# A change to a kernel

A Trainium2 kernel in raw Bass. Each change is traced through the code before it is run; then its result is given, and at the end why.

## The inputs

From the reference program:

~~~python
kernel_name = 'mk_macaron_d1_jaxref_r2_2e8390'
~~~

The reference program's inputs, by name, type and shape:

~~~text
L0_attn_x: float32 [8, 2048, 512]
L0_attn_x_proj_w: float32 [96, 512]
L0_attn_x_proj_b: float32 [96]
L0_attn_dt_proj_w: float32 [512, 64]
L0_attn_dt_proj_b: float32 [512]
L0_attn_A_log: float32 [512, 16]
L0_ffn_W_r: float32 [512, 512]
L0_ffn_W_k: float32 [512, 512]
L0_ffn_W_v: float32 [512, 512]
L0_ffn_mu_r: float32 [512]
L0_ffn_mu_k: float32 [512]
~~~

## The kernel

This version passes the check below.

~~~python
from contextlib import ExitStack
import concourse.bass as bass
from concourse import mybir
F32 = mybir.dt.float32
ALU = mybir.AluOpType
ACT = mybir.ActivationFunctionType
P = 128
T = 512
TT = T // P
D = 512
DG = D // P
N = 16
RANK = 64
PROJ = RANK + 2 * N
EPS = 1e-5
RING = 4
BG = 1
H_DEEP = 3
DBX_DEEP = 3
W_DEEP = 2
PER_BATCH = 4
WEIGHTS_LOADED = 16 * 11
AHEAD = 1
SUM_LATER = 6
WEIGH_LATER = 6
BEGUN_LATER = 4
STORE_AT = 6
LOAD_AT = 6
LN_LATER = 11
PHASES = 4 * N
def some(piece, lag, *ks):
    return [(piece, k, lag) for k in ks]
ORDER = (some("K1", 0, 0, 1, 2, 3)
         + some("R1", 0, 0, 1, 2)
         + some("V1", 0, 0)
         + some("R1", 0, 3)
         + some("T2", 2, 0, 1, 2)
         + some("V1", 0, 1, 2)
         + some("T2", 2, 3)
         + some("V1", 0, 3)
         + some("K2", 2, 0, 1, 2, 3)
         + some("R2", 2, 0)
         + some("Z", 0, 0, 1, 2, 3)
         + some("R2", 2, 1)
         + some("P", 0, 0)
         + some("R2", 2, 2)
         + some("C", 0, 0)
         + some("D", 0, 0, 1, 2, 3)
         + some("V2", 2, 0)
         + some("R2", 2, 3)
         + some("T1", -1, 0)
         + some("V2", 2, 1)
         + some("T1", -1, 1, 2, 3)
         + some("V2", 2, 2, 3))
PE_COST = {"T": 0.5, "Z": 0.7, "C": 0.3, "V": 0.7, "D": 0.8}
PE_STEPS = {"T": 1, "Z": 1, "K": DG, "R": DG, "V": DG, "P": DG, "C": 1, "D": 1}
ACT_STEPS = {"T": 2, "Z": 1, "K": 2, "R": 1, "V": 0, "P": 2, "C": 1, "D": 1}
LATER = dict(T=0, Z=1, K=1, R=1, V=0, P=1, C=0, D=1, mix=1)
SOFTPLUS_LATER = 1
STATS_SLOT = 10
KIND = {"1": 0, "2": 1, "Z": 2}
LAGS = range(-1, 4)
SPLIT = 16
def tiles_on_vector(m):
    return 2 if m < SPLIT else 1
def tile_of(unit):
    m, q = divmod(unit, TT)
    return (0, 2, 1, 3)[q] if m < SPLIT else q
def on_vector(unit):
    return tile_of(unit) < tiles_on_vector(unit // TT)
SUMS, WEIGHED = (sum(on_vector(u) == own for u in range(4 * N)) for own in (True, False))
def read_of(unit):
    return sum(on_vector(u) == on_vector(unit) for u in range(unit + 1))
def timetable():
    pe, act, dve = ([[] for _ in range(PHASES)] for _ in range(3))
    pool = [[] for _ in range(N)]
    begun_at, filled_at, read_at, normed_at = {}, {}, {}, {}
    steps = [(lag, p, k, s) for p, k, lag in ORDER for s in range(PE_STEPS[p[0]])]
    costs = [PE_COST.get(p[0], 1.0) for _, p, _, _ in steps]
    for r, (lag, p, k, s) in enumerate(steps):
        phase = int(PHASES * sum(costs[:r]) / sum(costs))
        pe[phase].append((lag, p, k, s))
        begun_at.setdefault((p, k), lag * PHASES + phase)
        filled_at[p, k] = lag * PHASES + phase
    in_turn = sorted(filled_at, key=lambda piece: filled_at[piece] % PHASES)
    def place(table, at, *what, most=3):
        while len(table[at % PHASES]) >= most:
            at += 1
        table[at % PHASES].append((at // PHASES,) + what)
        return at
    def give_pool(at, what, k):
        slot = at // 4 + DBX_DEEP - 1
        pool[slot % N].append((slot // N, what, k, 0))
        return 4 * (slot - DBX_DEEP + 2) - 1
    for p, k in in_turn:
        at = filled_at[p, k] + LATER[p[0]]
        for s in range(ACT_STEPS[p[0]]):
            at = place(act, at + (p[0] == "K" and s >= 1), p, k, s)
        read_at[p, k] = at
        if (p, k) == ("D", DG - 1):
            at += SOFTPLUS_LATER
            act[at % PHASES].insert(0, (at // PHASES, "L", 0, 0))
    for p, k in in_turn:
        if p[0] == "T":
            for s in range(2):
                read_at[p, k] = place(dve, read_at[p, k] + LATER["mix"] * (s == 0), p, k, s)
        if p[0] == "V":
            at = place(dve, max(filled_at[p, k], read_at["R" + p[1], k]) + LATER["V"], p, k, 0)
            read_at[p, k] = give_pool(at, "A" + p[1], k)
    for kind, at in (("2", 2 * PHASES + LN_LATER), ("Z", read_at["V1", TT - 1] + 1), ("1", -PHASES + 4 * STATS_SLOT)):
        for s in range(TT + 1):
            if kind == "Z" and s < TT:
                at = read_at["V1", s] + 1
            at = place(dve, at, "S" + kind, 0, s)
        at = give_pool(at, "N" + kind, 0) + 2
        for s in range(TT):
            at = place(act, at, "N" + kind, 0, s, most=2)
        normed_at[kind] = at
    check_order(begun_at, filled_at, read_at, normed_at)
    return pe, act, dve, pool
def check_order(begun_at, filled_at, read_at, normed_at):
    for piece in ("T1", "T2", "Z"):
        kind = piece[-1]
        assert begun_at[piece, 0] > normed_at[kind], (piece, begun_at[piece, 0], normed_at[kind])
    for before, after, wrap in (("T2", "Z", 2), ("Z", "1", 1), ("T1", "2", -2)):
        gap = normed_at[after] - TT - filled_at[before, DG - 1] + wrap * PHASES
        assert gap > 0, (before, after, gap)
    for which in "12":
        assert begun_at["K" + which, 0] > max(read_at["T" + which, g] for g in range(DG)), ("K", which)
        assert begun_at["V" + which, 0] > max(read_at["K" + which, g] for g in range(DG)), ("V", which)
    assert begun_at["P", 0] > max(read_at["Z", g] for g in range(DG))
    assert filled_at["C", 0] > read_at["P", 0]
    flat = [(p, k) for p, k, _ in ORDER]
    for new, old in zip(flat, flat[-RING:] + flat[:-RING]):
        begun = begun_at[new] % PHASES
        read = filled_at[old] % PHASES + read_at[old] - filled_at[old]
        assert begun + PHASES * (filled_at[old] % PHASES > begun) >= read - 1, (new, old)
class Step:
    def __init__(self, i, chunks):
        self.i, self.chunks = i, chunks
    def has(self, lag):
        return 0 <= self.i - lag < self.chunks
    def due(self, entries):
        return [(p, k, s, self.i - lag) for lag, p, k, s in entries if self.has(lag)]
def bank_table(chunks):
    table = {}
    for i in range(-1, chunks + 3):
        for piece, k, lag in ORDER:
            if 0 <= i - lag < chunks:
                table[i - lag, piece, k] = len(table)
    return table
def macaron_kernel(nc, x, ident, wr_t, wk_t, wv_t, mu_r, mu_k, xp_t, xp_b, dt_t, dt_b, a_log, scratch, out):
    chunks = x.shape[0]
    fills = bank_table(chunks)
    pe_share, act_share, dve_share, pool_share = timetable()
    assert chunks % PER_BATCH == 0 and chunks >= 8
    with ExitStack() as ctx:
        def sb(name, shape):
            return ctx.enter_context(nc.sbuf_tensor(name, shape, F32))
        def ps(name, shape):
            return ctx.enter_context(nc.psum_tensor(name, shape, F32))
        def sem(name):
            return ctx.enter_context(nc.semaphore(name))
        eye = sb("eye", [P, P])
        w_r = sb("w_r", [P, DG, D])
        w_k = sb("w_k", [P, DG, D])
        w_v = sb("w_v", [P, DG, D])
        w_x = sb("w_x", [P, DG, PROJ])
        w_dt = sb("w_dt", [RANK + 1, D])
        b_x = sb("b_x", [PROJ, 1])
        mu = sb("mu", [P, 2, DG])
        one_mu = sb("one_mu", [P, 2, DG])
        neg_a = sb("neg_a", [P, DG, N])
        zero = sb("zero", [P, 2, DG])
        eps = sb("eps", [P, TT])
        minus_half = sb("minus_half", [P, TT])
        minus_one = sb("minus_one", [P, TT])
        ones = sb("ones", [P, DG])
        xs = sb("xs", [P, RING, TT, D])
        xn = sb("xn", [P, TT, D])
        mixed = sb("mixed", [P, 2, DG, T + 1])
        carry = sb("carry", [P, 2, 2, DG])
        key = sb("key", [P, DG, T])
        gate = sb("gate", [P, TT, D])
        z_t = sb("z_t", [P, DG, T])
        dt_r = sb("dt_r", [RANK + 1, T])
        bc_t = sb("bc_t", [2 * N, T])
        bc_tok = sb("bc_tok", [P, 2, TT, 2 * N])
        dt = sb("dt", [P, 2, DG, T])
        u = sb("u", [P, DG, T])
        b_all = sb("b_all", [P, 2, BG, T])
        dbx = sb("dbx", [P, DBX_DEEP, DG, T])
        h = sb("h", [P, H_DEEP, DG, T])
        weighed = sb("weighed", [P, W_DEEP, TT - 1, D])
        state = sb("state", [P, N, DG])
        stats = sb("stats", [P, 3, TT, 6])
        mean_var = sb("mean_var", [P, 3, TT, 2])
        rstd = sb("rstd", [P, 3, TT])
        shift = sb("shift", [P, 3, TT])
        spare = sb("spare", [P, 1])
        ring = ps("ring", [P, RING, 512])
        dec = ps("dec", [P, 2, 512])
        h_tok = ps("h_tok", [P, 2, 512])
        weights_in = sem("weights_in")
        consts = sem("consts")
        a_exp = sem("a_exp")
        x_in = [sem(f"x_in{b}") for b in range(RING)]
        stored = sem("stored")
        scratch_in = sem("scratch_in")
        b_in = [sem(f"b_in{b}") for b in range(2)]
        filled = sem("filled")
        done = [sem(f"done{b}") for b in range(RING)]
        bn_done = [sem(f"bn_done{k}") for k in range(3)]
        stats_ready = [sem(f"stats_ready{k}") for k in range(3)]
        small = [sem(f"small{k}") for k in range(3)]
        normed = [sem(f"normed{k}") for k in range(3)]
        turned = sem("turned")
        carried = sem("carried")
        squared = sem("squared")
        x_added = sem("x_added")
        dt_ready = sem("dt_ready")
        u_ready = sem("u_ready")
        dbx_ready = sem("dbx_ready")
        saved = sem("saved")
        dec_ready = sem("dec_ready")
        scanned = sem("scanned")
        h_turned = sem("h_turned")
        summed = sem("summed")
        weighed_done = sem("weighed_done")
        landed = sem("landed")
        def after(value):
            return value if value > 0 else None
        def ffn_number(kind, j):
            if kind == 0:
                return j if j <= 2 else 2 * j - 2
            return min(2 * j + 3, chunks + j)
        def bank(j, piece, k):
            return fills[j, piece, k] % RING
        def bank_filled(it, j, piece, k):
            return filled, after(fills[j, piece, k] + 1)
        def read_through(it, j, piece, k):
            b = bank(j, piece, k)
            return done[b], after(fills[j, piece, k] // RING + 1)
        def transposed_before(it, phase):
            last = 0
            for i in (it.i - 1, it.i):
                for entries in pe_share[:phase if i == it.i else PHASES]:
                    for lag, piece, k, _ in entries:
                        if piece[0] in "TZ" and (i - lag, piece, k) in fills:
                            last = fills[i - lag, piece, k] + 1
            return last
        def program(eng, body):
            for i in range(-1, chunks + 3):
                body(Step(i, chunks))
        block = ctx.enter_context(nc.Block())
        @block.sync
        def _(sp):
            for dst, src in ((eye[:], ident), (mu[:, 0], mu_r), (mu[:, 1], mu_k), (b_x[:], xp_b),
                             (neg_a[:], a_log), (w_k[:], wk_t), (w_r[:], wr_t), (w_v[:], wv_t), (w_x[:], xp_t),
                             (w_dt[0:RANK, :], dt_t), (w_dt[RANK:RANK + 1, :], dt_b)):
                sp.dma_start(dst, src).then_inc(weights_in, 16)
            def load_b(j, group):
                half = group % 2
                rows = scratch[j % 2, BG * group:BG * (group + 1), :].unsqueeze(0).broadcast_to([P, BG, T])
                sp.dma_start(b_all[:, half], rows).then_inc(b_in[half], 16)
            def dram_chunk(tensor, j):
                return tensor[j].rearrange("(t p) d -> p t d", p=P)
            def body(it):
                for group in range(2, N // BG):
                    if group == STORE_AT and it.has(3):
                        j = it.i - 3
                        sp.wait_ge(x_added, TT * (ffn_number(1, j) + 1))
                        sp.dma_start(dram_chunk(out, j), xs[:, j % RING]).then_inc(stored, 16)
                    if group == LOAD_AT and it.has(-1):
                        j = it.i + 1
                        if it.has(3):
                            sp.wait_ge(stored, 16 * (it.i - 2))
                        sp.dma_start(xs[:, j % RING], dram_chunk(x, j)).then_inc(x_in[j % RING], 16)
                    if it.has(1):
                        sp.wait_ge(dbx_ready, after(N * (it.i - 1) + BG * (group - 1)))
                        load_b(it.i - 1, group)
                if it.has(0):
                    j = it.i
                    sp.wait_ge(*read_through(it, j, "P", 0))
                    sp.dma_start(scratch[j % 2, 0:N // 2], bc_t[0:N // 2, :]).then_inc(scratch_in, 16)
                    if (at := after(N * j - BG)) is not None:
                        sp.wait_ge(dbx_ready, at)
                    sp.dma_start(scratch[j % 2, N // 2:N], bc_t[N // 2:N, :]).then_inc(scratch_in, 16)
                    sp.wait_ge(scratch_in, after(32 * (j + 1)))
                    load_b(j, 0)
                    if (at := after(N * j)) is not None:
                        sp.wait_ge(dbx_ready, at)
                    load_b(j, 1)
            program(sp, body)
            sp.wait_ge(stored, 16 * chunks)
        @block.gpsimd
        def _(pool):
            pool.memset(zero[:], 0.0)
            pool.memset(eps[:], EPS)
            pool.memset(minus_half[:], -0.5)
            pool.memset(minus_one[:], -1.0)
            pool.memset(ones[:], 1.0)
            pool.memset(mixed[:, :, :, T:T + 1], 0.0)
            pool.wait_ge(weights_in, WEIGHTS_LOADED)
            pool.tensor_scalar(one_mu[:], mu[:], -1.0, 1.0, ALU.mult, ALU.add)
            pool.tensor_scalar(w_v[:], w_v[:], 0.25, None, ALU.mult).then_inc(consts, 1)
            pool.wait_ge(a_exp, 1)
            pool.tensor_scalar(neg_a[:], neg_a[:], -1.0, None, ALU.mult).then_inc(consts, 1)
            def scale_and_shift(it, j, kind):
                pool.wait_ge(stats_ready[kind], after(TT * (j + 1)))
                if (at := after(TT * j)) is not None:
                    pool.wait_ge(normed[kind], at)
                pool.tensor_tensor(rstd[:, kind], mean_var[:, kind, :, 1], eps[:], ALU.add).then_inc(
                    small[kind], 1)
                pool.tensor_tensor(shift[:, kind], mean_var[:, kind, :, 0], minus_one[:], ALU.mult).then_inc(
                    small[kind], 1)
                pool.wait_ge(small[kind], after(4 * j + 2))
                pool.tensor_tensor(rstd[:, kind], rstd[:, kind], minus_half[:], ALU.pow).then_inc(small[kind], 1)
                pool.wait_ge(small[kind], after(4 * j + 3))
                pool.tensor_tensor(shift[:, kind], shift[:, kind], rstd[:, kind], ALU.mult).then_inc(
                    small[kind], 1)
            def add(it, j, which, t):
                pool.wait_ge(*read_through(it, j, "V" + which, t))
                pool.tensor_tensor(xs[:, j % RING, t], xs[:, j % RING, t], gate[:, t], ALU.add).then_inc(
                    x_added, 1)
            def driving_terms(it, j):
                if (at := after(N * j)) is not None:
                    pool.wait_ge(dbx_ready, at)
                for g in range(DG):
                    if g == 0:
                        pool.wait_ge(dt_ready, j + 1)
                    pool.tensor_tensor(u[:, g], dt[:, j % 2, g], z_t[:, g], ALU.mult).then_inc(u_ready, 1)
            def save_state(j, n):
                pool.tensor_tensor(state[:, n, :], h[:, (N * j + n) % H_DEEP, :, T - 1], ones[:],
                                   ALU.mult).then_inc(saved, 1)
            def drive(it, j, n):
                if (at := after(DG * (N * j + n - DBX_DEEP + 1))) is not None:
                    pool.wait_ge(scanned, at)
                    save_state(*divmod(N * j + n - DBX_DEEP, N))
                if n == 0:
                    pool.wait_ge(u_ready, after(DG * (j + 1)))
                if n % BG == 0:
                    group = n // BG
                    pool.wait_ge(b_in[group % 2], after(16 * (N // BG // 2 * j + group // 2 + 1)))
                b_n = b_all[:, (n // BG) % 2, n % BG].unsqueeze(1).broadcast_to([P, DG, T])
                pool.tensor_tensor(dbx[:, (N * j + n) % DBX_DEEP], u[:], b_n, ALU.mult).then_inc(dbx_ready, 1)
            def accumulate(j, m):
                k, first = N * j + m, tiles_on_vector(m)
                pool.wait_ge(weighed_done, WEIGHED * j + read_of(TT * m + TT - 1))
                if m == SPLIT and m > 0:
                    pool.wait_ge(summed, SUMS * j + read_of(TT * m - 2))
                if k > 0:
                    pool.wait_ge(landed, 16 * k)
                pool.dma_start(xs[:, j % RING, first:TT], weighed[:, k % W_DEEP, first - 1:TT - 1],
                               accum_op=ALU.add).then_inc(landed, 16)
            def body(it):
                for slot in range(N):
                    if it.has(1):
                        drive(it, it.i - 1, slot)
                    for what, k, _, j in it.due(pool_share[slot]):
                        if what[0] == "A":
                            add(it, j, what[1], k)
                        if what[0] == "N":
                            scale_and_shift(it, j, KIND[what[1]])
                    j, m = divmod(N * (it.i - 1) + slot - BEGUN_LATER, N)
                    if 0 <= j < chunks:
                        accumulate(j, m)
                if it.has(0):
                    driving_terms(it, it.i)
            program(pool, body)
        @block.scalar
        def _(act):
            act.wait_ge(weights_in, WEIGHTS_LOADED)
            act.activation(neg_a[:], neg_a[:], ACT.Exp).then_inc(a_exp, 1)
            act.wait_ge(consts, 3)
            def decay(it, j, unit):
                n, g = unit // DG, unit % DG
                if n == 0:
                    act.wait_ge(dt_ready, j + 1)
                if (at := after(N * DG * j + unit - 1)) is not None:
                    act.wait_ge(scanned, at)
                act.activation(dec[:, unit % 2], dt[:, j % 2, g], ACT.Exp,
                               scale=neg_a[:, g, n:n + 1]).then_inc(dec_ready, 1)
            def first_x_prev(it, j, kind):
                q = ffn_number(kind, j)
                if kind == 0:
                    before = 1 if j > 2 else 0
                else:
                    before = 0 if j + 2 < chunks else 1
                if (at := after(DG * q)) is not None:
                    act.wait_ge(turned, at)
                act.copy(carry[:, before], mixed[:, :, :, T]).then_inc(carried, 1)
                act.wait_ge(carried, after(2 * q + 1))
                act.copy(mixed[:, :, :, 0], zero[:] if j % PER_BATCH == 0 else carry[:, kind]).then_inc(carried, 1)
                act.wait_ge(carried, after(2 * q + 2))
            def read_bank(it, j, piece, k, step):
                b = bank(j, piece, k)
                src, free, what = ring[:, b], done[b], piece[0]
                if step == 0:
                    if what == "Z" and k == 0:
                        if (at := after(DG * j)) is not None:
                            act.wait_ge(u_ready, at)
                    if what == "P":
                        if (at := after(32 * j)) is not None:
                            act.wait_ge(scratch_in, at)
                    if what == "C":
                        if (at := after(SUMS * (j - 1))) is not None:
                            act.wait_ge(summed, at)
                    act.wait_ge(*bank_filled(it, j, piece, k))
                    if what == "T" and k == 0:
                        first_x_prev(it, j, KIND[piece[1]])
                if what == "T":
                    ins = act.activation(mixed[:, step, k, 1:T + 1], src, ACT.Copy,
                                         scale=one_mu[:, step, k:k + 1])
                    if step == 1:
                        ins.then_inc(turned, 1)
                elif what == "K" and step == 0:
                    act.activation(key[:, k], src, ACT.Relu).then_inc(free, 1)
                elif what == "K":
                    act.wait_ge(*read_through(it, j, piece, k))
                    act.activation(key[:, k], key[:, k], ACT.Square).then_inc(squared, 1)
                elif what == "R":
                    if (at := after(TT * (ffn_number(KIND[piece[1]], j) - 1) + k + 1)) is not None:
                        act.wait_ge(x_added, at)
                    act.activation(gate[:, k], src, ACT.Tanh, scale=0.5).then_inc(free, 1)
                elif what == "Z":
                    act.copy(z_t[:, k], src).then_inc(free, 1)
                elif what == "P" and step == 0:
                    act.activation(dt_r[0:RANK, :], src[0:RANK], ACT.Identity, bias=b_x[0:RANK])
                elif what == "P":
                    act.activation(bc_t[:], src[RANK:PROJ], ACT.Identity, bias=b_x[RANK:PROJ]).then_inc(free, 1)
                elif what == "C":
                    act.copy(bc_tok[:, j % 2], src[:, 0:TT * 2 * N].rearrange("p (t c) -> p t c", t=TT)).then_inc(
                        free, 1)
                elif what == "D":
                    act.copy(dt[:, j % 2, k], src).then_inc(free, 1)
            def weigh(it, j, unit):
                m, t = unit // TT, tile_of(unit)
                k = N * j + m
                if read_of(unit) == 1:
                    act.wait_ge(*read_through(it, j, "C", 0))
                act.wait_ge(h_turned, N * TT * j + unit + 1)
                if k >= W_DEEP:
                    act.wait_ge(landed, 16 * (k - W_DEEP + 1))
                act.activation(weighed[:, k % W_DEEP, t - 1], h_tok[:, unit % 2], ACT.Copy,
                               scale=bc_tok[:, j % 2, t, N + m:N + m + 1]).then_inc(weighed_done, 1)
            def step_sizes(it, j):
                for g in range(DG):
                    act.wait_ge(*read_through(it, j, "D", g))
                act.activation(dt[:, j % 2], dt[:, j % 2], ACT.Softplus).then_inc(dt_ready, 1)
            def normalize(it, j, kind, t, phase):
                if t == 0:
                    act.wait_ge(small[kind], after(4 * (j + 1)))
                    if (at := after(transposed_before(it, phase))) is not None:
                        act.wait_ge(filled, at)
                act.activation(xn[:, t], xs[:, j % RING, t], ACT.Identity, scale=rstd[:, kind, t:t + 1],
                               bias=shift[:, kind, t:t + 1]).then_inc(normed[kind], 1)
            def body(it):
                for phase in range(PHASES):
                    if phase + AHEAD < PHASES and it.has(1):
                        decay(it, it.i - 1, phase + AHEAD)
                    if phase + AHEAD >= PHASES and it.has(0):
                        decay(it, it.i, phase + AHEAD - PHASES)
                    if not on_vector((phase - WEIGH_LATER) % PHASES):
                        if phase >= WEIGH_LATER and it.has(1):
                            weigh(it, it.i - 1, phase - WEIGH_LATER)
                        if phase < WEIGH_LATER and it.has(2):
                            weigh(it, it.i - 2, phase - WEIGH_LATER + PHASES)
                    for piece, k, step, j in it.due(act_share[phase]):
                        if piece == "L":
                            step_sizes(it, j)
                        elif piece[0] == "N":
                            normalize(it, j, KIND[piece[1]], step, phase)
                        else:
                            read_bank(it, j, piece, k, step)
            program(act, body)
        @block.vector
        def _(dve):
            dve.memset(dt_r[RANK:RANK + 1, :], 1.0).then_inc(consts, 1)
            dve.wait_ge(consts, 3)
            def scan(it, j, n, g):
                unit = n * DG + g
                if g == 0:
                    dve.wait_ge(dbx_ready, after(N * j + n + 1))
                    if (at := after(TT * (N * j + n - H_DEEP + 1))) is not None:
                        dve.wait_ge(h_turned, at)
                    if (at := after(N * j + n - H_DEEP + 1)) is not None:
                        dve.wait_ge(saved, at)
                dve.wait_ge(dec_ready, after(N * DG * j + unit + 1))
                dve.tensor_tensor_scan(h[:, (N * j + n) % H_DEEP, g], dec[:, unit % 2],
                                       dbx[:, (N * j + n) % DBX_DEEP, g],
                                       0.0 if j % PER_BATCH == 0 else state[:, n, g:g + 1],
                                       ALU.mult, ALU.add).then_inc(scanned, 1)
            def sum_column(it, j, unit):
                m, t = unit // TT, tile_of(unit)
                if unit == 0:
                    dve.wait_ge(*read_through(it, j, "C", 0))
                    dve.wait_ge(normed[2], after(TT * (j + 1)))
                dve.wait_ge(h_turned, N * TT * j + unit + 1)
                if m > 0:
                    dve.wait_ge(summed, SUMS * j + read_of(TT * (m - 1) + 2 * t))
                dve.scalar_tensor_tensor(
                    out=xs[:, j % RING, t], in0=h_tok[:, unit % 2], scalar=bc_tok[:, j % 2, t, N + m:N + m + 1],
                    in1=xs[:, j % RING, t], op0=ALU.mult, op1=ALU.add).then_inc(summed, 1)
            def statistics(it, j, kind, step):
                if step == 0 and kind == 0:
                    dve.wait_ge(x_in[j % RING], after(16 * (j // RING + 1)))
                if step == 0 and kind == 1:
                    dve.wait_ge(summed, SUMS * (j + 1))
                if step == tiles_on_vector(N - 1) and kind == 1:
                    dve.wait_ge(landed, 16 * N * (j + 1))
                if step < TT and kind == 2:
                    dve.wait_ge(x_added, after(TT * ffn_number(0, j) + step + 1))
                if step < TT:
                    if (at := after(TT * j)) is not None:
                        dve.wait_ge(stats_ready[kind], at)
                    dve.bn_stats(stats[:, kind, step], xs[:, j % RING, step]).then_inc(bn_done[kind], 1)
                else:
                    if (at := after(4 * j)) is not None:
                        dve.wait_ge(small[kind], at)
                    dve.wait_ge(bn_done[kind], after(TT * (j + 1)))
                    dve.memset(spare[:], 0.0)
                    for t in range(TT):
                        dve.bn_aggr(mean_var[:, kind, t], stats[:, kind, t]).then_inc(stats_ready[kind], 1)
            def mix(it, j, piece, k, step):
                kind, b = KIND[piece[1]], bank(j, piece, k)
                dve.wait_ge(turned, after(DG * ffn_number(kind, j) + k + 1))
                dst = mixed[:, step, k, 0:T]
                ins = dve.scalar_tensor_tensor(out=dst, in0=ring[:, b], scalar=mu[:, step, k:k + 1], in1=dst,
                                               op0=ALU.mult, op1=ALU.add)
                if step == 1:
                    ins.then_inc(done[b], 1)
            def gate_value(it, j, which, k):
                b = bank(j, "V" + which, k)
                dve.wait_ge(*bank_filled(it, j, "V" + which, k))
                dve.wait_ge(*read_through(it, j, "R" + which, k))
                dve.scalar_tensor_tensor(out=gate[:, k], in0=gate[:, k], scalar=1.0, in1=ring[:, b],
                                         op0=ALU.add, op1=ALU.mult).then_inc(done[b], 1)
            def body(it):
                for phase in range(PHASES):
                    n, unit = phase // 4, phase % 4
                    if it.has(1):
                        scan(it, it.i - 1, n, unit)
                    if on_vector((phase - SUM_LATER) % PHASES):
                        if phase >= SUM_LATER and it.has(1):
                            sum_column(it, it.i - 1, phase - SUM_LATER)
                        if phase < SUM_LATER and it.has(2):
                            sum_column(it, it.i - 2, phase - SUM_LATER + PHASES)
                    for piece, k, step, j in it.due(dve_share[phase]):
                        if piece[0] == "S":
                            statistics(it, j, KIND[piece[1]], step)
                        if piece[0] == "T":
                            mix(it, j, piece, k, step)
                        if piece[0] == "V":
                            gate_value(it, j, piece[1], k)
            program(dve, body)
        @block.tensor
        def _(pe):
            pe.wait_ge(weights_in, WEIGHTS_LOADED)
            pe.wait_ge(consts, 3)
            def turn_h(it, j, unit):
                m, t = unit // TT, tile_of(unit)
                if t == 0:
                    pe.wait_ge(scanned, DG * (N * j + m + 1))
                before, old = (j, unit - 2) if unit >= 2 else (j - 1, unit - 2 + PHASES)
                if before >= 0 and on_vector(old):
                    pe.wait_ge(summed, SUMS * before + read_of(old))
                if before >= 0 and not on_vector(old):
                    pe.wait_ge(weighed_done, WEIGHED * before + read_of(old))
                for g in range(DG):
                    ins = pe.transpose(h_tok[:, unit % 2, g * P:(g + 1) * P],
                                       h[:, (N * j + m) % H_DEEP, g, t * P:(t + 1) * P], eye[:])
                ins.then_inc(h_turned, 1)
            def operands(piece, k, step):
                c = step
                cols = slice(k * P, (k + 1) * P)
                if piece[0] == "K":
                    return w_k[:, c, cols], mixed[:, 1, c, 0:T]
                if piece[0] == "R":
                    return mixed[:, 0, c, cols], w_r[:, c]
                if piece[0] == "V":
                    return key[:, c, cols], w_v[:, c]
                return w_x[:, c], z_t[:, c]
            def fill_bank(it, j, piece, k, step):
                f, b = fills[j, piece, k], bank(j, piece, k)
                what, dst = piece[0], ring[:, bank(j, piece, k)]
                cols = slice(k * P, (k + 1) * P)
                if step == 0:
                    if (at := after(f // RING)) is not None:
                        pe.wait_ge(done[b], at)
                    if what in "TZ":
                        pe.wait_ge(normed[KIND[piece[-1]]], after(TT * (j + 1)))
                    if what == "K" and k == 0:
                        pe.wait_ge(*read_through(it, j, "T" + piece[1], DG - 1))
                    if what == "V" and k == 0:
                        pe.wait_ge(squared, after(DG * (ffn_number(KIND[piece[1]], j) + 1)))
                    if what == "P":
                        pe.wait_ge(*read_through(it, j, "Z", DG - 1))
                    if what == "C":
                        pe.wait_ge(*read_through(it, j, "P", 0))
                if what in "TZ":
                    for t in range(TT):
                        ins = pe.transpose(dst[:, t * P:(t + 1) * P], xn[:, t, cols], eye[:])
                elif what == "C":
                    for t in range(TT):
                        ins = pe.matmul(dst[:, t * 2 * N:(t + 1) * 2 * N], bc_t[:, t * P:(t + 1) * P],
                                        eye[0:2 * N, 0:2 * N], start=True, stop=True)
                elif what == "D":
                    ins = pe.matmul(dst, w_dt[:, cols], dt_r[:], start=True, stop=True)
                else:
                    stationary, moving = operands(piece, k, step)
                    ins = pe.matmul(dst[0:PROJ] if what == "P" else dst, stationary, moving,
                                    start=(step == 0), stop=(step == PE_STEPS[what] - 1))
                if step == PE_STEPS[what] - 1:
                    ins.then_inc(filled, 1)
            def body(it):
                for phase in range(PHASES):
                    if phase >= SUM_LATER and it.has(1):
                        turn_h(it, it.i - 1, phase - SUM_LATER)
                    if phase < SUM_LATER and it.has(2):
                        turn_h(it, it.i - 2, phase - SUM_LATER + PHASES)
                    for piece, k, step, j in it.due(pe_share[phase]):
                        fill_bank(it, j, piece, k, step)
            program(pe, body)
def kernel(L0_attn_x, L0_attn_x_proj_w, L0_attn_x_proj_b, L0_attn_dt_proj_w, L0_attn_dt_proj_b, L0_attn_A_log,
           L0_ffn_W_r, L0_ffn_W_k, L0_ffn_W_v, L0_ffn_mu_r, L0_ffn_mu_k):
    import concourse.bacc as bacc
    import numpy as np
    from concourse.bass_utils import run_bass_kernel_spmd
    def rows(w):
        w = np.asarray(w)
        return np.ascontiguousarray(w.reshape(-1, P, w.shape[1]).transpose(1, 0, 2))
    x = np.asarray(L0_attn_x)
    batch, length, _ = x.shape
    assert length == 4 * T
    arrays = {
        "x": np.ascontiguousarray(x.reshape(batch * length // T, T, D)),
        "ident": np.eye(P, dtype=np.float32),
        "wr_t": rows(np.asarray(L0_ffn_W_r).T),
        "wk_t": rows(np.asarray(L0_ffn_W_k).T),
        "wv_t": rows(np.asarray(L0_ffn_W_v).T),
        "mu_r": np.ascontiguousarray(np.asarray(L0_ffn_mu_r).reshape(DG, P).T),
        "mu_k": np.ascontiguousarray(np.asarray(L0_ffn_mu_k).reshape(DG, P).T),
        "xp_t": rows(np.asarray(L0_attn_x_proj_w).T),
        "xp_b": np.ascontiguousarray(np.asarray(L0_attn_x_proj_b).reshape(PROJ, 1)),
        "dt_t": np.ascontiguousarray(np.asarray(L0_attn_dt_proj_w).T),
        "dt_b": np.ascontiguousarray(np.asarray(L0_attn_dt_proj_b).reshape(1, D)),
        "a_log": rows(np.asarray(L0_attn_A_log)),
    }
    nc = bacc.Bacc("TRN2", target_bir_lowering=False, num_devices=1)
    args = {name: nc.dram_tensor(f"in_{name}", a.shape, mybir.dt.from_np(a.dtype), kind="ExternalInput").ap()
            for name, a in arrays.items()}
    scratch = nc.dram_tensor("scratch_b", (2, N, T), F32, kind="Internal").ap()
    out = nc.dram_tensor("out_y", arrays["x"].shape, F32, kind="ExternalOutput").ap()
    macaron_kernel(nc, **args, scratch=scratch, out=out)
    got = run_bass_kernel_spmd(nc, [{f"in_{name}": a for name, a in arrays.items()}], core_ids=[0])
    return got.results[0]["out_y"].reshape(batch, length, D)
~~~

## The check

Each version is built for the chip and then run in the instruction-level simulator with its race detector on. The run must end, and the outputs must be finite and agree with the reference within bounds. A version can fail by a data race, a semaphore race, a deadlock, NaN or inf, wrong values, a read of memory that it has not written, or a refusal by the build. The simulator fills memory that was never written with NaN and refuses most reads of bytes that still belong to an earlier tile.

## Change 1, to the kernel above

~~~diff
--- before.py
+++ after.py
@@ -19,7 +19,8 @@
 DBX_DEEP = 3
 W_DEEP = 2
 PER_BATCH = 4
-WEIGHTS_LOADED = 16 * 11
+FIRST_LOADED = 16 * 3
+WEIGHTS_LOADED = 16 * 6
 AHEAD = 1
 SUM_LATER = 6
 WEIGH_LATER = 6
@@ -201,7 +202,12 @@
         ring = ps("ring", [P, RING, 512])
         dec = ps("dec", [P, 2, 512])
         h_tok = ps("h_tok", [P, 2, 512])
+        first_in = sem("first_in")
+        w_k_in = sem("w_k_in")
+        w_r_in = sem("w_r_in")
         weights_in = sem("weights_in")
+        constants = sem("constants")
+        one_mu_ready = sem("one_mu_ready")
         consts = sem("consts")
         a_exp = sem("a_exp")
         x_in = [sem(f"x_in{b}") for b in range(RING)]
@@ -255,27 +261,33 @@
         block = ctx.enter_context(nc.Block())
         @block.sync
         def _(sp):
-            for dst, src in ((eye[:], ident), (mu[:, 0], mu_r), (mu[:, 1], mu_k), (b_x[:], xp_b),
-                             (neg_a[:], a_log), (w_k[:], wk_t), (w_r[:], wr_t), (w_v[:], wv_t), (w_x[:], xp_t),
+            def dram_chunk(tensor, j):
+                return tensor[j].rearrange("(t p) d -> p t d", p=P)
+            def load_x(j):
+                sp.dma_start(xs[:, j % RING], dram_chunk(x, j)).then_inc(x_in[j % RING], 16)
+            load_x(0)
+            for dst, src in ((eye[:], ident), (mu[:, 0], mu_r), (mu[:, 1], mu_k)):
+                sp.dma_start(dst, src).then_inc(first_in, 16)
+            sp.dma_start(w_k[:], wk_t).then_inc(w_k_in, 16)
+            sp.dma_start(w_r[:], wr_t).then_inc(w_r_in, 16)
+            for dst, src in ((w_v[:], wv_t), (b_x[:], xp_b), (neg_a[:], a_log), (w_x[:], xp_t),
                              (w_dt[0:RANK, :], dt_t), (w_dt[RANK:RANK + 1, :], dt_b)):
                 sp.dma_start(dst, src).then_inc(weights_in, 16)
             def load_b(j, group):
                 half = group % 2
                 rows = scratch[j % 2, BG * group:BG * (group + 1), :].unsqueeze(0).broadcast_to([P, BG, T])
                 sp.dma_start(b_all[:, half], rows).then_inc(b_in[half], 16)
-            def dram_chunk(tensor, j):
-                return tensor[j].rearrange("(t p) d -> p t d", p=P)
             def body(it):
                 for group in range(2, N // BG):
                     if group == STORE_AT and it.has(3):
                         j = it.i - 3
                         sp.wait_ge(x_added, TT * (ffn_number(1, j) + 1))
                         sp.dma_start(dram_chunk(out, j), xs[:, j % RING]).then_inc(stored, 16)
-                    if group == LOAD_AT and it.has(-1):
+                    if group == LOAD_AT and it.has(-1) and it.i >= 0:
                         j = it.i + 1
                         if it.has(3):
                             sp.wait_ge(stored, 16 * (it.i - 2))
-                        sp.dma_start(xs[:, j % RING], dram_chunk(x, j)).then_inc(x_in[j % RING], 16)
+                        load_x(j)
                     if it.has(1):
                         sp.wait_ge(dbx_ready, after(N * (it.i - 1) + BG * (group - 1)))
                         load_b(it.i - 1, group)
@@ -295,17 +307,20 @@
             sp.wait_ge(stored, 16 * chunks)
         @block.gpsimd
         def _(pool):
-            pool.memset(zero[:], 0.0)
-            pool.memset(eps[:], EPS)
-            pool.memset(minus_half[:], -0.5)
-            pool.memset(minus_one[:], -1.0)
-            pool.memset(ones[:], 1.0)
-            pool.memset(mixed[:, :, :, T:T + 1], 0.0)
-            pool.wait_ge(weights_in, WEIGHTS_LOADED)
-            pool.tensor_scalar(one_mu[:], mu[:], -1.0, 1.0, ALU.mult, ALU.add)
-            pool.tensor_scalar(w_v[:], w_v[:], 0.25, None, ALU.mult).then_inc(consts, 1)
-            pool.wait_ge(a_exp, 1)
-            pool.tensor_scalar(neg_a[:], neg_a[:], -1.0, None, ALU.mult).then_inc(consts, 1)
+            pool.memset(zero[:], 0.0).then_inc(constants, 1)
+            pool.memset(eps[:], EPS).then_inc(constants, 1)
+            pool.memset(minus_half[:], -0.5).then_inc(constants, 1)
+            pool.memset(minus_one[:], -1.0).then_inc(constants, 1)
+            pool.memset(ones[:], 1.0).then_inc(constants, 1)
+            pool.memset(mixed[:, :, :, T:T + 1], 0.0).then_inc(constants, 1)
+            pool.wait_ge(constants, 6)
+            pool.wait_ge(first_in, FIRST_LOADED)
+            pool.tensor_scalar(one_mu[:], mu[:], -1.0, 1.0, ALU.mult, ALU.add).then_inc(one_mu_ready, 1)
+            def prepare_weights():
+                pool.wait_ge(weights_in, WEIGHTS_LOADED)
+                pool.tensor_scalar(w_v[:], w_v[:], 0.25, None, ALU.mult).then_inc(consts, 1)
+                pool.wait_ge(a_exp, 1)
+                pool.tensor_scalar(neg_a[:], neg_a[:], -1.0, None, ALU.mult).then_inc(consts, 1)
             def scale_and_shift(it, j, kind):
                 pool.wait_ge(stats_ready[kind], after(TT * (j + 1)))
                 if (at := after(TT * j)) is not None:
@@ -365,14 +380,18 @@
                     j, m = divmod(N * (it.i - 1) + slot - BEGUN_LATER, N)
                     if 0 <= j < chunks:
                         accumulate(j, m)
+                if it.i == -1:
+                    prepare_weights()
                 if it.has(0):
                     driving_terms(it, it.i)
             program(pool, body)
         @block.scalar
         def _(act):
-            act.wait_ge(weights_in, WEIGHTS_LOADED)
-            act.activation(neg_a[:], neg_a[:], ACT.Exp).then_inc(a_exp, 1)
-            act.wait_ge(consts, 3)
+            act.wait_ge(one_mu_ready, 1)
+            def prepare_decays():
+                act.wait_ge(weights_in, WEIGHTS_LOADED)
+                act.activation(neg_a[:], neg_a[:], ACT.Exp).then_inc(a_exp, 1)
+                act.wait_ge(consts, 3)
             def decay(it, j, unit):
                 n, g = unit // DG, unit % DG
                 if n == 0:
@@ -473,11 +492,13 @@
                             normalize(it, j, KIND[piece[1]], step, phase)
                         else:
                             read_bank(it, j, piece, k, step)
+                if it.i == -1:
+                    prepare_decays()
             program(act, body)
         @block.vector
         def _(dve):
             dve.memset(dt_r[RANK:RANK + 1, :], 1.0).then_inc(consts, 1)
-            dve.wait_ge(consts, 3)
+            dve.wait_ge(first_in, FIRST_LOADED)
             def scan(it, j, n, g):
                 unit = n * DG + g
                 if g == 0:
@@ -556,8 +577,7 @@
             program(dve, body)
         @block.tensor
         def _(pe):
-            pe.wait_ge(weights_in, WEIGHTS_LOADED)
-            pe.wait_ge(consts, 3)
+            pe.wait_ge(first_in, FIRST_LOADED)
             def turn_h(it, j, unit):
                 m, t = unit // TT, tile_of(unit)
                 if t == 0:
@@ -586,6 +606,13 @@
                 what, dst = piece[0], ring[:, bank(j, piece, k)]
                 cols = slice(k * P, (k + 1) * P)
                 if step == 0:
+                    if (j, k) == (0, 0) and what == "K":
+                        pe.wait_ge(w_k_in, 16)
+                    if (j, k) == (0, 0) and what == "R":
+                        pe.wait_ge(w_r_in, 16)
+                    if (j, k) == (0, 0) and what == "V":
+                        pe.wait_ge(weights_in, WEIGHTS_LOADED)
+                        pe.wait_ge(consts, 3)
                     if (at := after(f // RING)) is not None:
                         pe.wait_ge(done[b], at)
                     if what in "TZ":
~~~

### Trace

1. The diff in its order.
 - Constants: `FIRST_LOADED = 48` is new and `WEIGHTS_LOADED` goes from 176 to 96.
 - New semaphores: `first_in`, `w_k_in`, `w_r_in`, `constants`, `one_mu_ready`.
 - Sync: `load_x(0)` goes first, the eleven loads are split over four semaphores, and the load in `body` gains `it.i >= 0`.
 - GpSimd: the memsets count on `constants`; `one_mu` is made early; the `w_v` and `neg_a` work moves into `prepare_weights()` at the end of i = -1.
 - ScalarE: waits `one_mu_ready`; Exp of `neg_a` and `consts` 3 move to the end of i = -1.
 - VectorE and TensorE: start after `first_in` only.
 - `fill_bank`: waits for weights at (j, k) = (0, 0) of K, R and V.

2. Load counts. `first_in` receives `eye`, `mu[:, 0]`, `mu[:, 1]`: 3 × 16 = 48. `w_k_in` and `w_r_in` receive 16 each. `weights_in` receives `w_v`, `b_x`, `neg_a`, `w_x`, and two parts of `w_dt`: 6 × 16 = 96. All eleven loads are still present. The Trainium skill's DMA page warns that intermediate values with two DMAs on one semaphore prove nothing; here each wait asks for the full total (48, 16, 16, 96), so no subset of increments meets it.

3. x loads. Does chunk 0 get loaded twice, or some chunk not at all? At i = -1 `it.has(-1)` is 0 <= 0, true, but `it.i >= 0` blocks it; `load_x(0)` already raised `x_in[0]` to 16. At i = 0, j = 1; at i = 3, j = 4 with `stored` >= 16, reusing slot 0; at i = chunks - 2 the last chunk is loaded. `statistics` waits `x_in[j % RING]` at 16·(j//4 + 1), so the counts per slot agree. `load_x(0)` writes fresh `xs` with no earlier accessor. `dram_chunk` is defined above its first use. Each chunk is loaded once.

4. `mu` and `one_mu`. GpSimd reads `mu` after `first_in` 48. VectorE reads `mu` in `mix` after its own `first_in` 48. ScalarE uses `one_mu` as scale in the T pieces, after `act.wait_ge(one_mu_ready, 1)`, which is attached to the producing `tensor_scalar`. The pointer scalar is therefore complete before its reader.

5. Memset constants. ScalarE reads `zero[:]` and `mixed[:, :, :, T]` in `first_x_prev` at i = -1, long before `consts` 3. Is the memset finished by then? `pool.wait_ge(constants, 6)` counts all six memsets and stands before the `one_mu` instruction, so `one_mu_ready` = 1 carries that completion to ScalarE. `eps`, `minus_half`, `minus_one` and `ones` are read by GpSimd itself after that same wait, so its own cores are covered too. VectorE writes `mixed` columns 0:T only after `turned`, which ScalarE raises later. This closes on the wait of 6 and on `one_mu_ready`.

6. `eye`. The first TensorE work at i = -1 is T1 of chunk 0, using `xn` and `eye`. TensorE waits `first_in` 48, and `normed[0]` 4 for `xn`. Fills 0 to 3 have f // 4 = 0, so no `done` wait. No weight is touched in i = -1, since every weight-using piece has lag 0 or 2.

7. Weights on TensorE. At i = 0 the ORDER starts with K1, k = 0, j = 0, step 0: it waits `w_k_in` 16. Then R1 0 waits `w_r_in` 16. Could a piece use `w_v`, `w_x` or `w_dt` before V1 0? The order is K1 0–3, R1 0–2, V1 0, R1 3, V1 1–3, then Z, P, C, D. V1 0 at j = 0 waits `weights_in` 96 and `consts` 3; P (`w_x`) and D (`w_dt`) follow on the same queue. K1 1–3 and R1 1–3 follow their own first piece. Later chunks come after. The T2, K2 and V2 entries have lag 2, hence i >= 2. D also reads row 64 of `dt_r`, memset by VectorE with a `consts` increment; `consts` 3 includes it. Every operand has its wait.

8. `consts`. Increments: VectorE's memset, GpSimd's `w_v`, GpSimd's `neg_a`: total 3, and every waiter asks for 3, so the mixed sources cannot satisfy it early. VectorE dropped its `consts` wait: does it read anything that wait guarded? Its operands are `mu`, `ring`, `h_tok`, `bc_tok`, `xs`, `gate`, `dec`, `dbx`, `state`, each with its own semaphore; `w_v` and `neg_a` are not among them.

9. `neg_a` and `b_x` on ScalarE. First `decay` is under `it.has(0)` at i = 0, phase 63 (at i = -1 `has(0)` is 0 <= -1, false). `P` with `b_x` has lag 0 or later. `prepare_decays` at the end of i = -1 waits `weights_in` 96, runs Exp, waits `consts` 3. GpSimd waits `a_exp` 1 before its in-place negation. Load, Exp, negate, read are chained.

10. Deadlock across the i = -1 boundary. ScalarE blocks on `consts` 3 until GpSimd reaches the end of i = -1. GpSimd's i = -1 body holds `scale_and_shift` for kind 0: statistics start at -64 + 40 = phase 40; the slot is about 13, still lag -1. It needs `stats_ready[0]` = 4 from VectorE, which needs `x_in[0]`, issued first on sync. No ScalarE step after `prepare_decays` is needed by it.
 ScalarE reaches its end after `normalize` (`small[0]` 4, from GpSimd) and T1 reads (`filled`, from TensorE in i = -1). TensorE's new V wait lies in i = 0, after all T1 of i = -1. GpSimd's `a_exp` comes from ScalarE before ScalarE's own `consts` wait. VectorE `mix` needs only `turned`. TensorE K1 0 needs all mixes of T1, which do not depend on the weights. The dependency chain is acyclic: GpSimd N1, ScalarE T1, Exp, negate, `consts`.

11. Sync at i = -1 does nothing more: `has(3)`, `has(1)` and `has(0)` are false. So no load queued before blocks a later one.

12. Operands. No instruction is new in kind: the memsets and tensor_scalars gain increments only, all on SBUF. Five semaphores added to about fifty stay below the 256 on the core that the Trainium skill's overview states, of which some are reserved. No buffer grows.

13. Weighing. The riskiest new access is ScalarE's early use of `zero`, `mixed` column T and `one_mu` without `consts`; `act.wait_ge(one_mu_ready, 1)` closes it. The late `w_v` scaling is closed by `pe.wait_ge(consts, 3)` at V1 0. No unordered access, ambiguous wait or cycle was found, so the forecast is a pass.

Verdict before the run: it passes the check (chance of passing: 92 in 100).

### Result

The version passed the check.

## Why change 1 passed

A near version failed with a data race:

~~~text
RaceCondition: Single-core race (core 0)
READ(eps) without proper synchronization with prior op WRITE(eps) which is Pool instruction #6, but this READ is only synchronized with Pool instructions through #4.
Prior Instruction I-1341 :  PL Memset out=[dt.float32@eps_set:[[4, 128], [1, 4]]] mode=Const constant=925353388 
Current Instruction I-1349 :  PL TensorTensor wait:S[stats_ready0]>=4 out=[dt.float32@rstd_set:[[12, 128], [1, 4]]] in=[dt.float32@mean_var_set+1:[[24, 128], [2, 4]], dt.float32@eps_set:[[4, 128], [1, 4]]] op=AluOpType.add  update:S[small0]++1
~~~

From that version to this one:

~~~diff
--- before.py
+++ after.py
@@ -207,4 +207,5 @@
         w_r_in = sem("w_r_in")
         weights_in = sem("weights_in")
+        constants = sem("constants")
         one_mu_ready = sem("one_mu_ready")
         consts = sem("consts")
@@ -307,10 +308,11 @@
         @block.gpsimd
         def _(pool):
-            pool.memset(zero[:], 0.0)
-            pool.memset(eps[:], EPS)
-            pool.memset(minus_half[:], -0.5)
-            pool.memset(minus_one[:], -1.0)
-            pool.memset(ones[:], 1.0)
-            pool.memset(mixed[:, :, :, T:T + 1], 0.0)
+            pool.memset(zero[:], 0.0).then_inc(constants, 1)
+            pool.memset(eps[:], EPS).then_inc(constants, 1)
+            pool.memset(minus_half[:], -0.5).then_inc(constants, 1)
+            pool.memset(minus_one[:], -1.0).then_inc(constants, 1)
+            pool.memset(ones[:], 1.0).then_inc(constants, 1)
+            pool.memset(mixed[:, :, :, T:T + 1], 0.0).then_inc(constants, 1)
+            pool.wait_ge(constants, 6)
             pool.wait_ge(first_in, FIRST_LOADED)
             pool.tensor_scalar(one_mu[:], mu[:], -1.0, 1.0, ALU.mult, ALU.add).then_inc(one_mu_ready, 1)
~~~

The place most easily broken is the start of the GpSimd program. Before change 1, the memsets had no increment, but `pool.wait_ge(weights_in, WEIGHTS_LOADED)` was followed by `w_v` work, `pool.wait_ge(a_exp, 1)` and the `neg_a` instruction before any reader of `eps`. Change 1 moves that work to the end of i = -1, behind the first `scale_and_shift`, which reads `eps` and `minus_one`.

What keeps it right is `.then_inc(constants, 1)` on each of the six memsets and `pool.wait_ge(constants, 6)` before `one_mu`. The wait orders the memsets for GpSimd's later reads, and the increment on `one_mu_ready` hands the order to ScalarE for `zero` and column T of `mixed`.

The near version lacks exactly these lines. Its message names the pair: Memset I-1341 writing `eps` and TensorTensor I-1349 reading it, both on Pool, with the read "only synchronized with Pool instructions through #4" while the write is #6. Rule, from the message and the Trainium skill's GPSIMD page: program order on Pool is not completion; the check asks for a wait that carries the producer's completion or an explicit drain, and the page itself states the hazard for partitions that a different core wrote. In the old kernel the order is likely to have come by way of `consts`: `dve.wait_ge(consts, 3)`, which GpSimd's later instructions raise, stood before the statistics whose `stats_ready` GpSimd awaits, and change 1 drops that wait. Neither `weights_in` nor `a_exp` depends on a memset. No run shows that mechanism.

On a chip. No chip run of this version is shown, and a pass in the simulator leaves that open.

The trace in hindsight. Step 5 decided it: it names `pool.wait_ge(constants, 6)`, for GpSimd's own reads, and `one_mu_ready`, for ScalarE's. Step 10 has one wrong number in "the slot is about 13, still lag -1". `place` lets three entries share a phase and nothing else stands in phases 40 and 41, so the five steps land at 40, 40, 40, 41 and 41. The last is -23 counted with its lag, and `give_pool` gives -23 // 4 + 2 = -4, which is slot 12 at lag -1; the lag and the conclusion hold. Step 8's list of VectorE operands leaves out `mixed` and `stats`, which wait on `turned` and `bn_done`, and the step does not see that the dropped `consts` wait also carried the memsets' order back to GpSimd through `stats_ready`; the wait of step 5 replaces it. Step 12's "about fifty" semaphores are 42 by count, so 47 after the change. Recounted: 3 × 16 = 48, 6 × 16 = 96, six memsets, `consts` 3. The pass settles the deadlock doubt of step 10 and the weight waits of step 7 in the simulator.

To carry over. When setup work is moved later on GpSimd, check whether the waits moved with it, or dropped on another engine, also ordered earlier memsets before their readers on the same queue, and look for a completion count that replaces them.
